# A change to a kernel

A Trainium2 kernel in raw Bass. Each change is traced through the code before it is run; then its result is given, and at the end why.

## The inputs

From the reference program:

~~~python
kernel_name = 'mk_sandwich_d1_jaxref_r4_2397e0'
~~~

The reference program's inputs, by name, type and shape:

~~~text
L0_attn_h_t: float32 [4, 2048, 512]
L0_attn_Wc: float32 [512, 128]
L0_attn_bc: float32 [128]
L0_attn_Wcq: float32 [128, 512]
L0_attn_bcq: float32 [512]
L0_attn_Wqr: float32 [128, 256]
L0_attn_bqr: float32 [256]
L0_attn_Wckv: float32 [512, 128]
L0_attn_bckv: float32 [128]
L0_attn_Wck: float32 [128, 512]
L0_attn_bck: float32 [512]
L0_attn_Wkr: float32 [512, 256]
L0_attn_bkr: float32 [256]
L0_attn_Wv: float32 [128, 512]
L0_attn_bv: float32 [512]
L0_attn_Wo: float32 [512, 512]
L0_attn_bo: float32 [512]
L0_ffn_gate_w: float32 [64, 512]
L0_ffn_gate_up_proj: float32 [64, 512, 384]
L0_ffn_down_proj: float32 [64, 192, 512]
L0_ffn_shared_gate_w: float32 [384, 512]
L0_ffn_shared_up_w: float32 [384, 512]
L0_ffn_shared_down_w: float32 [512, 384]
~~~

## The kernel

This version passes the check below. Parts that the changes do not touch are left out, as marked.

~~~python
from contextlib import ExitStack
import numpy as np
import concourse.bass as bass
from concourse import mybir
F32 = mybir.dt.float32
F32R = mybir.dt.float32r
BF16 = mybir.dt.bfloat16
I32 = mybir.dt.int32
U32 = mybir.dt.uint32
ALU = mybir.AluOpType
ACT = mybir.ActivationFunctionType
AX = mybir.AxisListType
P = 128
T = 4 * 2048
NT = T // P
D = 512
KD = D // P
H = 16
DH = 32
DR = 16
DQ = DH + DR
HS = 64
DC = 128
SCALE = 1.0 / float(np.sqrt(DQ))
E = 64
TOPK = 6
CAP = 128
I = 192
SI = 384
EPS = 1e-5
B4 = 4
NBLK = P // (2 * B4)
BIG = 1.0e30
PI = I // 2
NW = 4
G = 2
GU = SI + E // 2
C_ID, C_TRI, C_NEG, C_IOTA, C_ROW, C_TILE, C_MISS, C_END = np.cumsum([0, P, P, B4, P, 1, 1, 1]).tolist()
def constants():
    c = np.zeros((P, C_END), np.float32)
    p = np.arange(P)
    c[:, C_ID:C_ID + P] = np.eye(P)
    c[:, C_TRI:C_TRI + P] = p[:, None] <= p[None, :]
    c[:, C_NEG:C_NEG + B4] = np.where((p[:, None] // H) % B4 == np.arange(B4), 0.0, -BIG)
    c[:, C_IOTA:C_IOTA + P] = p[None, :]
    c[:, C_ROW] = p
    c[:, C_TILE] = P * p
    c[:, C_MISS] = P - T - p
    return c
class Count:
    def __init__(self, sem, per, total, n=1, place=0):
        self.sem, self.per, self.total, self.n, self.place = sem, per, total, n, place
    def at(self, t, k=None):
        k = self.per if k is None else k
        if not isinstance(t, int):
            return t * (self.per // self.n) + (k - self.place * self.per // self.n)
        m = (t - self.place) // self.n
        return min(max(m * self.per + k, 0) if m >= 0 else 0, self.total // self.n * self.per)
def settle(eng):
    eng.nop(nofuse=True)
def layer_kernel(nc, x, cst, w_lat, b_lat, w_q, b_q, w_ck, b_ck, w_v, b_v, w_o, b_o,
                 w_gu, w_sd, w_eg, w_ed, out):
    x1_d = nc.dram_tensor("x1_scratch", (T, D), F32).ap()
    xf_d = nc.dram_tensor("xf_scratch", (T + CAP, D + E), F32).ap()
    acc_d = [nc.dram_tensor(f"acc_scratch{n}", (T + CAP, D), F32).ap() for n in range(2)]
    h_d = nc.dram_tensor("h_scratch", (T, SI), F32).ap()
    v_d = nc.dram_tensor("v_scratch", (2, P, D), F32).ap()
    o_d = nc.dram_tensor("o_scratch", (2, P, D), F32).ap()
    rank_d = nc.dram_tensor("rank_scratch", (NT, E, P), BF16).ap()
    with ExitStack() as ctx:
        def sb(name, shape, dt=F32):
            return ctx.enter_context(nc.sbuf_tensor(name, shape, dt))
        with ExitStack() as early:
            wlat, wq, wck, wv = (early.enter_context(nc.sbuf_tensor(name, shape, F32R)) for name, shape in (
# ... lines 75 to 77 left out
        w_in = [Count(ctx.enter_context(nc.semaphore(f"w_in{n}")), 32, E, NW, n) for n in range(NW)]
        w1_d = w_eg.rearrange("e (p c) n -> (e p) (c n)", c=KD)
        w2_d = w_ed.rearrange("e (p c) n -> (e p) (c n)", c=2)
        def load_expert(sp, e, place):
            a, b = ((w1_d[e * P:(e + 1) * P, :], w2_d[e * PI:(e + 1) * PI, :]) if isinstance(e, int) else
                    (w1_d[bass.ts(e, P), :], w2_d[bass.ts(e, PI), :]))
            sp.dma_start(w1[:, place].rearrange("p c n -> p (c n)"), a).then_inc(w_in[place].sem, 16)
            sp.dma_start(w2[0:PI, place].rearrange("p c n -> p (c n)"), b).then_inc(w_in[place].sem, 16)
# ... lines 86 to 88 left out
        ranks_in = ctx.enter_context(nc.semaphore("ranks_in"))
# ... lines 90 to 92 left out
def group(ap):
    return ap.rearrange("(g p r) d -> (g p) (r d)", p=P, r=G)
def token_pipeline(nc, x, cst, w_lat, b_lat, w_q, b_q, w_ck, b_ck, w_v, b_v, w_o, b_o, w_gu,
                   x1_d, xf_d, h_d, acc_d, v_d, o_d, rank_d, wlat, wq, wck, wv, load_expert, c, tri, all_ranks, ranks_in):
    ctx = ExitStack()
    with ctx:
        def sb(name, shape, dt=F32):
            return ctx.enter_context(nc.sbuf_tensor(name, shape, dt))
        def sem(name):
            return ctx.enter_context(nc.semaphore(name))
        def count(name, per=1, n=1, place=0):
            return Count(sem(name), per, NT, n, place)
        bank = [ctx.enter_context(nc.psum_tensor(f"bank{n}", [P, 512], F32)) for n in range(2, 8)]
        score_ps = ctx.enter_context(nc.psum_tensor("score_ps", [P, 1024], F32))
        b2, b3, b4, b5, b6, b7 = (b[:] for b in bank)
        s0, s1 = score_ps[:, 0:512], score_ps[:, 512:1024]
        rank_ps = s1[0:E, 0:P]
        ident = c[:, C_ID:C_ID + P]
        mhalf = sb("mhalf", [P, 1])
        wo = sb("wo", [P, 2, KD, D], F32R)
        wgu = sb("wgu", [P, 2, KD, 2 * GU], F32R)
        blat = sb("blat", [P, 512])
        bq = sb("bq", [P, H * DQ])
        bck = sb("bck", [P, D])
        bv = sb("bv", [P, D])
        bo = sb("bo", [P, D])
        xin = sb("xin", [P, 2, D])
        xn = sb("xn", [P, D])
        xT = sb("xT", [P, 2, KD, P], F32R)
        lat = sb("lat", [P, 2 * DC])
        latT = sb("latT", [P, 2, 2, 2, P], F32R)
        q = sb("q", [P, H, HS])
        k = sb("k", [P, 2, H, HS])
        v = sb("v", [P, D])
        vbd = sb("vbd", [P, 2, NBLK, 2, DH])
        qT_all = sb("qT", [P, P, H])
        kT_all = sb("kT", [P, P, H])
        qT, kT = qT_all[0:DQ], kT_all[0:DQ]
        prob = sb("prob", [P, NBLK, B4, H])
        probT = sb("probT", [P, 8, P])
        o = sb("o", [P, D])
        oin = sb("oin", [P, D])
        oT = sb("oT", [P, 2, KD, P], F32R)
        y = sb("y", [P, D])
# ... lines 137 to 153 left out
        srec = sb("srec", [P, NBLK])
        lg = sb("lg", [P, E + 2])
        top = sb("top", [P, 8])
        rep = sb("rep", [P, 8])
        lgr = sb("lgr", [P, E + 2])
        ntop = sb("ntop", [P, 1])
        ex = sb("ex", [P, E])
        esum = sb("esum", [P, 1])
        erec = sb("erec", [P, 1])
        chosen = sb("chosen", [P, E], BF16)
        rank = sb("rank", [E, 2, P], BF16)
        qs, ks = qT_all[:].rearrange("p t h -> p (t h)"), kT_all[:].rearrange("p t h -> p (t h)")
        vs = vbd[:].rearrange("p a n b d -> p (a n b d)")
        ps, pts = prob[:].rearrange("p n t h -> p (n t h)"), probT[:].rearrange("p n t -> p (n t)")
        parts = [(qs[:, 512 * n:512 * n + 512], wlat, n, w_lat[n * P:(n + 1) * P, :]) for n in range(KD)]
        parts += [(ks[:, 0:H * DQ], wq, 0, w_q), (ks[:, 768:1280], wck, 0, w_ck), (ks[:, 1280:1792], wv, 0, w_v)]
        parts += [(vs[:, D * n:D * n + D], wo, n, w_o[n * P:(n + 1) * P, :]) for n in range(KD)]
        parts += [(stage, wgu, n, w_gu[n * P:(n + 1) * P, :])
                  for n, stage in enumerate((ps[:, 0:2 * GU], pts[:, 0:2 * GU], qs[:, 0:2 * GU], qs[:, 1024:1024 + 2 * GU]))]
        SPLIT_BEFORE = {13: 4, 14: 4}
        PART_AT = [-1] * 4 + [0] * 9 + [1] * 2
        consts_in = sem("consts_in")
# ... lines 176 to 179 left out
        part_lo = sem("part_lo")
        scratch_init = sem("scratch_init")
        zeroed = sem("zeroed")
# ... lines 183 to 186 left out
        v_in = [count(f"v_in{n}", 32, 2, n) for n in range(2)]
# ... lines 188 to 215 left out
        a_pT = count("a_pT", 2)
# ... lines 217 to 223 left out
        d_latT = count("d_latT")
        d_oT = count("d_oT")
        d_xfT = count("d_xfT")
        d_y = count("d_y")
        d_lat = count("d_lat", 2)
        d_q = count("d_q", 2)
        d_k = count("d_k")
        d_v = count("d_v")
        d_s = count("d_s", 9)
        d_pv = count("d_pv")
        d_h = count("d_h", 4)
        d_r = count("d_r", 9)
        g_rstd = [count(f"g_rstd{n}", 2) for n in range(3)]
        g_x1 = count("g_x1")
        block = ctx.enter_context(nc.Block())
        FIRST, LOOP, LAST = -2, 8, NT + 6
        REST = NT - 2
        PAIRS = (REST - LOOP) // 2
        assert LOOP + 2 * PAIRS == REST
        def active(t):
            return not isinstance(t, int) or 0 <= t < NT
        def pipeline(eng, iteration):
            for i in range(FIRST, LOOP):
                iteration(i, i % 2)
            with eng.Fori(0, PAIRS) as r:
                for u in range(2):
                    iteration(r * 2 + (LOOP + u), (LOOP + u) % 2)
            for i in range(REST, LAST):
                iteration(i, i % 2)
        def rows(ap, t):
            return ap[t * P:(t + 1) * P, :] if isinstance(t, int) else ap[bass.ts(t, P), :]
        @block.sync
        def _(sp):
# ... lines 257 to 259 left out
            for n, (stage, _, _, src) in enumerate(parts):
                if n in SPLIT_BEFORE:
                    sp.wait_ge(part_lo, SPLIT_BEFORE[n])
                sp.dma_start(stage, src).then_inc(part_in[n], 16)
                if n == KD - 1:
                    sp.dma_start(blat[:], b_lat.partition_broadcast(P)).then_inc(latent_bias_in, 16)
            def load_ranks(a, b):
                sp.dma_start(all_ranks[a:b].rearrange("n e t -> n (e t)"),
                             rank_d[a:b].rearrange("n e t -> n (e t)")).then_inc(ranks_in, 16)
            def iteration(i, par):
                if active(i - 3):
                    sp.wait_ge(d_pv.sem, d_pv.at(i - 3))
                    sp.wait_ge(o_in.sem, o_in.at(i - 5))
                    dst = o_d[1 - par].rearrange("(c g b t) (h d) -> g b (t h) c d", c=8, g=2, b=2, h=H)
                    src = o[:].rearrange("p (c b d) -> p b c d", c=8, b=2)
                    for g in range(2):
                        for b in range(2):
                            sp.dma_start(dst[g, b], src[64 * g:64 * g + 64, b]).then_inc(o_out.sem, 16)
                    sp.wait_ge(o_out.sem, o_out.at(i - 3))
                    sp.wait_ge(pe_oT.sem, pe_oT.at(i - 4))
# ... lines 280 to 284 left out
                if isinstance(i, int) and i == FIRST:
                    sp.wait_ge(zeroed, 2)
                    sp.dma_start(xf_d[T:T + CAP, :], zero[:]).then_inc(scratch_init, 16)
                    for a in acc_d:
# ... lines 289 to 297 left out
                if active(i - 5):
                    for a in acc_d:
                        sp.dma_start(rows(a, i - 5), zero[:, 0:D]).then_inc(acc_out.sem, 16)
                if active(i - 6):
                    sp.wait_ge(a_rank.sem, a_rank.at(i - 6))
                    settle(sp)
                    dst = rank_d[i - 6] if isinstance(i, int) else rank_d[bass.ds(i - 6, 1)].rearrange("o e t -> (o e) t")
                    sp.dma_start(dst, rank[:, par, :]).then_inc(rank_out[par].sem, 16)
                if isinstance(i, int) and i == 1:
                    sp.wait_ge(zeroed, 3)
                if active(i - 1):
                    sp.wait_ge(d_v.sem, d_v.at(i - 1))
                    sp.wait_ge(v_in[1 - par].sem, v_in[1 - par].at(i - 3))
                    sp.dma_start(v_d[1 - par], v[:]).then_inc(v_out.sem, 16)
                    sp.wait_ge(v_out.sem, v_out.at(i - 1))
                    settle(sp)
                    sp.wait_ge(pe_pv.sem, pe_pv.at(i - 3))
                    settle(sp)
                    src = v_d[1 - par].rearrange("(cg b t) (j d) -> b (t j) cg d", cg=NBLK, b=2, j=H)
                    for b in range(2):
                        sp.dma_start(vbd[64 * b:64 * b + 64, 1 - par, :, b, :], src[b]).then_inc(v_in[1 - par].sem, 16)
                if active(i - 5):
                    sp.wait_ge(d_r.sem, d_r.at(i - 5))
                    settle(sp)
                    sp.dma_start(rows(xf_d, i - 5), xf[:, 1 - par, :]).then_inc(xf_out[1 - par].sem, 16)
                    sp.wait_ge(d_h.sem, d_h.at(i - 5))
                    settle(sp)
                    sp.dma_start(rows(h_d, i - 5), h[:]).then_inc(h_out.sem, 16)
                if isinstance(i, int) and i == NT + 2:
                    for n in range(2):
# ... lines 328 to 343 left out
        def _(pe):
            pe.wait_ge(consts_in, 16)
            pe.wait_ge(cast_done, 1)
            def transposes(dst, srcs, done):
                for n, s in enumerate(srcs):
                    last = nc.tensor.transpose(dst[0:s.shape[1], n * P:(n + 1) * P], s, ident)
                last.then_inc(done.sem, 1)
            def product(dst, lhs, rhs, low, t, done):
                for n, (a, b) in enumerate(zip(lhs, rhs)):
                    nc.tensor.matmul(dst, a[:, 0], b[:, 0], start=(n == 0), stop=False)
                    nc.tensor.matmul(dst, a[:, 0], b[:, 1], start=False, stop=False)
                pe.wait_ge(low.sem, low.at(t))
                for n, (a, b) in enumerate(zip(lhs, rhs)):
                    last = nc.tensor.matmul(dst, a[:, 1], b[:, 0], start=False, stop=(n == len(lhs) - 1))
                last.then_inc(done.sem, 1)
            def turn(src, done, n, dst):
                transposes(dst, [src[:, 2 * m:2 * m + 2, :].rearrange("p h d -> p (h d)")
                                 for m in range(4 * n, 4 * n + 4)], done)
            def scores(blocks):
                for blk in blocks:
                    for g in range(2):
                        t0 = (blk // 2) * 16 + g * 8 + (blk % 2) * B4
                        last = nc.tensor.matmul(score_ps[64 * g:64 * g + 64, blk * 64:blk * 64 + 64],
                                                qT[:, t0:t0 + B4, :].rearrange("p t h -> p (t h)"),
                                                kT[:, t0:t0 + B4, :].rearrange("p t h -> p (t h)"),
                                                start=True, stop=True)
                return last
            def iteration(i, par):
# ... lines 372 to 378 left out
                if isinstance(i, int) and i == 0:
                    pe.wait_ge(part_lo, KD)
                if isinstance(i, int) and i == 1:
                    pe.wait_ge(part_lo, KD + 3)
                if isinstance(i, int) and i == 2:
                    pe.wait_ge(part_lo, len(parts))
                if active(i):
                    pe.wait_ge(a_xT.sem, a_xT.at(i))
                    pe.wait_ge(d_q.sem, d_q.at(i - 2))
                    product(b5, [xT[:, :, n, :] for n in range(KD)], [wlat[:, :, n, :] for n in range(KD)], d_xT, i, pe_lat)
                if active(i - 5):
                    pe.wait_ge(d_ln[2].sem, d_ln[2].at(i - 5))
                    pe.wait_ge(a_pT.sem, a_pT.at(i - 3, 1))
                    transposes(s0, [xf[:, 1 - par, n * P:(n + 1) * P] for n in range(KD)], pe_xfT)
                if active(i - 2):
                    pe.wait_ge(d_k.sem, d_k.at(i - 2))
                    pe.wait_ge(d_lat.sem, d_lat.at(i - 2))
                    pe.wait_ge(a_qT.sem, a_qT.at(i - 2, 2))
                    turn(k[:, par], pe_kT, 0, b3)
                    pe.wait_ge(d_xT.sem, d_xT.at(i))
                    turn(k[:, par], pe_kT, 1, b2)
                if active(i - 1):
# ... lines 401 to 408 left out
                            d_xfT, i - 5, pe_gu)
                if active(i - 5):
                    pe.wait_ge(d_pv.sem, d_pv.at(i - 3))
                    product(b4[:, 0:GU], [xfT[:, :, n, :] for n in range(KD)], [wgu[:, :, n, GU:] for n in range(KD)],
                            d_xfT, i - 5, pe_gu)
                if active(i - 2):
                    pe.wait_ge(a_kT.sem, a_kT.at(i - 2))
                    pe.wait_ge(d_xfT.sem, d_xfT.at(i - 5))
                    pe.wait_ge(a_pT.sem, a_pT.at(i - 3))
                    settle(pe)
                    scores(range(0, NBLK // 2)).then_inc(pe_s.sem, 1)
                if active(i - 3):
                    pe.wait_ge(o_in.sem, o_in.at(i - 3))
                    pe.wait_ge(a_kT.sem, a_kT.at(i - 2, 2))
                    transposes(b3, [oin[:, n * P:(n + 1) * P] for n in range(KD)], pe_oT)
                if active(i - 2):
                    pe.wait_ge(a_rank.sem, a_rank.at(i - 6))
                    settle(pe)
                    scores(range(NBLK // 2, NBLK)).then_inc(pe_s.sem, 1)
                if active(i - 1):
                    pe.wait_ge(d_h.sem, d_h.at(i - 5))
# ... lines 430 to 457 left out
                if active(i - 5):
                    pe.wait_ge(d_r.sem, d_r.at(i - 5, 7))
                    pe.wait_ge(a_pT.sem, a_pT.at(i - 2))
                    nc.tensor.matmul(rank_ps, chosen[:], tri[:], start=True, stop=True).then_inc(pe_rank.sem, 1)
                if active(i - 2):
                    pe.wait_ge(a_pT.sem, a_pT.at(i - 2))
                    pe.wait_ge(d_q.sem, d_q.at(i - 1, 1))
                    pe.wait_ge(v_in[par].sem, v_in[par].at(i - 2))
                    settle(pe)
                    for n in range(8):
                        for g in range(2):
                            last = nc.tensor.matmul(b4[64 * g:64 * g + 64, n * 64:n * 64 + 64],
                                                    probT[:, n, 64 * g:64 * g + 64],
                                                    vbd[:, par, 2 * n + g].rearrange("p b d -> p (b d)"),
                                                    start=True, stop=True)
                    last.then_inc(pe_pv.sem, 1)
            pipeline(pe, iteration)
        @block.scalar
        def _(act):
            def split(i):
                for n, (stage, w, m, _) in enumerate(parts):
                    if PART_AT[n] == i:
                        act.wait_ge(part_in[n], 16)
                        nc.scalar.copy(w[:, 0, m, :], stage).then_inc(part_hi, 1)
            def copy(dst, src, done):
                nc.scalar.copy(dst, src).then_inc(done.sem, 1)
            def iteration(i, par):
                def spread(dst, src, done, n):
                    dv = dst.rearrange("p t (m a) -> p a m t", a=2)
                    for a in range(2):
                        copy(dv[:, a, 4 * n:4 * n + 4, :],
                             src[64 * a:64 * a + DQ, :].rearrange("p (m t) -> p m t", t=P), done)
                if isinstance(i, int) and i == 0:
                    for dst, src in ((bq, b_q), (bck, b_ck), (bv, b_v), (bo, b_o)):
                        act.dma_start(dst[:], src.partition_broadcast(P)).then_inc(biases_in, 16)
                if isinstance(i, int) and i in PART_AT:
                    split(i)
                if isinstance(i, int) and i == 2:
                    act.wait_ge(part_lo, len(parts))
                if active(i - 2):
                    act.wait_ge(pe_s.sem, pe_s.at(i - 3))
# ... lines 499 to 548 left out
        def _(dve):
            nc.vector.memset(zero[:], 0.0).then_inc(zeroed, 1)
            nc.vector.memset(q[:], 0.0)
            nc.vector.memset(k[:], 0.0)
# ... lines 553 to 555 left out
            nc.vector.memset(rep[:, 6:7], -1.0e38)
            nc.vector.memset(rep[:, 7:8], -2.0e38).then_inc(zeroed, 1)
            dve.wait_ge(consts_in, 16)
            nc.vector.tensor_copy(tri[:], c[:, C_TRI:C_TRI + P]).then_inc(cast_done, 1)
            dve.wait_ge(zeroed, 2)
            dve.wait_ge(cast_done, 1)
            def split(i):
                for n, (stage, w, m, _) in enumerate(parts):
                    if PART_AT[n] == i:
                        dve.wait_ge(part_hi, n + 1)
                        nc.vector.tensor_tensor(w[:, 1, m, :], stage, w[:, 0, m, :].bitcast(F32),
                                                ALU.subtract).then_inc(part_lo, 1)
            def stats(n, src, t):
                nc.vector.bn_stats(st[n][:], src).then_inc(d_ln[n].sem, 1)
                dve.wait_ge(d_ln[n].sem, d_ln[n].at(t, 1))
                dve.wait_ge(g_rstd[n].sem, g_rstd[n].at(t - 1))
                settle(dve)
                nc.vector.bn_aggr(mv[n][:], st[n][:]).then_inc(d_ln[n].sem, 1)
            def normalise(n, dst, src, t):
                dve.wait_ge(g_rstd[n].sem, g_rstd[n].at(t))
                nc.vector.tensor_scalar(dst, src, mv[n][:, 0:1], rstd[n][:, 0:1], ALU.subtract,
                                        ALU.mult).then_inc(d_ln[n].sem, 1)
            def low_part(dst, src, done):
                nc.vector.tensor_tensor(dst[:, 1].rearrange("p k t -> p (k t)"), src,
                                        dst[:, 0].bitcast(F32).rearrange("p k t -> p (k t)"),
                                        ALU.subtract).then_inc(done.sem, 1)
            def gated(i, n, b):
                dve.wait_ge(a_th.sem, a_th.at(i - 5, n + 1))
                dve.wait_ge(h_out.sem, h_out.at(i - 6))
                nc.vector.scalar_tensor_tensor(th[:, n, :], th[:, n, :], 1.0, b[:, 0:I], ALU.add,
                                               ALU.mult).then_inc(d_h.sem, 1)
                if n == 0:
                    dve.wait_ge(a_gate.sem, a_gate.at(i - 6))
                    dve.wait_ge(d_r.sem, d_r.at(i - 6))
                nc.vector.tensor_copy(lg[:, n * 32:n * 32 + 32], b[:, 2 * I:GU]).then_inc(d_r.sem, 1)
                dve.wait_ge(d_h.sem, d_h.at(i - 5, 2 * n + 1))
                nc.vector.scalar_tensor_tensor(h[:, n * I:(n + 1) * I], th[:, n, :], 0.5, b[:, I:2 * I], ALU.mult,
                                               ALU.mult).then_inc(d_h.sem, 1)
            def iteration(i, par):
                if active(i + 1):
# ... lines 596 to 631 left out
                if active(i - 5):
# ... lines 633 to 635 left out
                    dve.wait_ge(d_r.sem, d_r.at(i - 5, 3))
                    nc.vector.tensor_scalar(ntop[:], top[:, 0:1], -1.0, None, ALU.mult).then_inc(d_r.sem, 1)
                    nc.vector.tensor_copy(rep[:, 0:TOPK], top[:, 0:TOPK]).then_inc(d_r.sem, 1)
                    dve.wait_ge(d_r.sem, d_r.at(i - 5, 5))
# ... lines 640 to 688 left out
                if active(i - 1):
                    dve.wait_ge(pe_k.sem, pe_k.at(i - 1))
                    nc.vector.tensor_tensor(k[:, 1 - par, :, 0:DH], b6[:].rearrange("p (h d) -> p h d", d=DH),
                                            bck[:].rearrange("p (h d) -> p h d", d=DH), ALU.add).then_inc(d_k.sem, 1)
                if active(i - 3):
                    dve.wait_ge(g_x1.sem, g_x1.at(i - 4))
# ... lines 695 to 698 left out
                if active(i - 5):
                    dve.wait_ge(a_gate.sem, a_gate.at(i - 5))
                    nc.vector.reciprocal(erec[:], esum[:]).then_inc(d_r.sem, 1)
                    dve.wait_ge(d_r.sem, d_r.at(i - 5, 8))
                    nc.vector.tensor_scalar(xf[:, 1 - par, D:D + E], ex[:], erec[:, 0:1], None, ALU.mult).then_inc(d_r.sem, 1)
                if active(i - 2):
                    dve.wait_ge(a_exp.sem, a_exp.at(i - 2))
                    nc.vector.tensor_reduce(ssum[:], prob[:].rearrange("p n t h -> p n (t h)"), AX.X,
                                            ALU.add).then_inc(d_s.sem, 1)
                    dve.wait_ge(d_s.sem, d_s.at(i - 2, 8))
                    dve.wait_ge(d_pv.sem, d_pv.at(i - 3))
                    nc.vector.reciprocal(srec[:], ssum[:]).then_inc(d_s.sem, 1)
                if active(i - 2):
                    dve.wait_ge(pe_pv.sem, pe_pv.at(i - 2))
                    dve.wait_ge(o_out.sem, o_out.at(i - 3))
                    dve.wait_ge(d_s.sem, d_s.at(i - 2))
                    nc.vector.tensor_tensor(o[:].rearrange("p (n d) -> p n d", d=DH),
                                            b4[:].rearrange("p (n d) -> p n d", d=DH),
                                            srec[:].unsqueeze(2).broadcast_to([P, NBLK, DH]), ALU.mult).then_inc(d_pv.sem, 1)
            pipeline(dve, iteration)
        @block.gpsimd
        def _(pool):
            pool.wait_ge(zeroed, 2)
            def root(n, t):
                pool.wait_ge(d_ln[n].sem, d_ln[n].at(t, 2))
                settle(pool)
                nc.gpsimd.tensor_scalar(ve[n][:], mv[n][:, 1:2], EPS, None, ALU.add).then_inc(g_rstd[n].sem, 1)
                pool.wait_ge(g_rstd[n].sem, g_rstd[n].at(t, 1))
                nc.gpsimd.tensor_tensor(rstd[n][:], ve[n][:], mhalf[:], ALU.pow).then_inc(g_rstd[n].sem, 1)
            def iteration(i, par):
                if active(i + 1):
                    root(0, i + 1)
                if active(i - 4):
                    root(2, i - 4)
                if isinstance(i, int) and i == 0:
                    pool.wait_ge(part_lo, 11)
                    nc.gpsimd.memset(vbd[:], 0.0).then_inc(zeroed, 1)
                if active(i - 3):
                    root(1, i - 3)
                    pool.wait_ge(d_ln[1].sem, d_ln[1].at(i - 3))
                    pool.wait_ge(xres_in.sem, xres_in.at(i - 3))
                    pool.wait_ge(x1_out.sem, x1_out.at(i - 4))
                    pool.wait_ge(d_ln[2].sem, d_ln[2].at(i - 4))
                    nc.gpsimd.tensor_tensor(x1[:], yn[:], xres[:], ALU.add).then_inc(g_x1.sem, 1)
            pipeline(pool, iteration)
def experts_and_norm(nc, w1, w2, w_in, load_expert, xf_d, h_d, acc_d, x1_d, w_sd, out, c, tri, rank, ranks_in):
    with ExitStack() as ctx:
        def sb(name, shape, dt=F32):
            return ctx.enter_context(nc.sbuf_tensor(name, shape, dt))
        def count(name, per=1, n=1, place=0):
            return Count(ctx.enter_context(nc.semaphore(name)), per, E, n, place)
        rowsT_ps, hidT_ps, out_ps, ends_ps = (ctx.enter_context(nc.psum_tensor(f"e_ps{n}", [P, 512], F32))[:]
                                             for n in range(4))
        gu_bank = [ctx.enter_context(nc.psum_tensor(f"e_gu{n}", [P, 512], F32))[:] for n in range(2)]
        gu_ps = [b[:, 0:2 * I] for b in gu_bank]
        find_ps = [ctx.enter_context(nc.psum_tensor(f"e_find{n}", [P, 256], F32))[:] for n in range(2)]
        ident, iota, row, tile, miss_at = (c[:, n:n + w] for n, w in ((C_ID, P), (C_IOTA, CAP), (C_ROW, 1), (C_TILE, 1),
                                                                      (C_MISS, 1)))
# ... lines 757 to 782 left out
        NR = 8
# ... lines 784 to 790 left out
        setup = ctx.enter_context(nc.semaphore("setup"))
# ... lines 792 to 808 left out
        def tiles(name, per=1):
            return Count(ctx.enter_context(nc.semaphore(name)), per, NT)
        def groups(name, per=1, n=1, place=0):
            return Count(ctx.enter_context(nc.semaphore(name)), per, NG, n, place)
        NG = NT // G
        wsd_in = ctx.enter_context(nc.semaphore("wsd_in"))
        wsd_hi = ctx.enter_context(nc.semaphore("wsd_hi"))
        wsd_lo = ctx.enter_context(nc.semaphore("wsd_lo"))
        ready = ctx.enter_context(nc.semaphore("f_ready"))
# ... lines 818 to 830 left out
        FIRST, LOOP, LAST = -5, 6, E + 1
        ROUNDS = (E - 5 - LOOP) // NW
        REST = LOOP + ROUNDS * NW
        assert REST + 5 <= E
        def active(e):
            return not isinstance(e, int) or 0 <= e < E
        def pipeline(eng, iteration):
            for j in range(FIRST, LOOP):
                iteration(j, j % NW)
            with eng.Fori(0, ROUNDS) as r:
                for u in range(NW):
                    iteration(r * NW + (LOOP + u), (LOOP + u) % NW)
            for j in range(REST, LAST):
                iteration(j, j % NW)
        def ring(eng, body):
            for u in range(NR):
                body(u, u)
            with eng.Fori(1, NG // NR - 1) as r:
                for u in range(NR):
                    body(r * NR + u, u)
            for u in range(NR):
                body(NG - NR + u, u)
        def rows(ap, t):
            return ap[t * P:(t + 1) * P, :] if isinstance(t, int) else ap[bass.ts(t, P), :]
        @block.sync
        def _(sp):
            with sp.Fori(1, E // NW) as r:
                for u in range(NW):
                    sp.wait_ge(e_out.sem, e_out.at((r - 1) * NW + u))
                    settle(sp)
                    load_expert(sp, r * NW + u, u)
            def load_hidden(g, u):
                sp.dma_start(hid_rows[:, u], rows(group(h_d), g)).then_inc(h_in[u].sem, 16)
            def load_residual(g, u):
                sp.dma_start(res[:, u], rows(group(x1_d), g)).then_inc(res_in[u].sem, 16)
            def load_routed(g, u):
                for dst, a in zip((acc[:, u], acc2[u]), acc_d):
                    sp.dma_start(dst, rows(group(a[0:T, :]), g)).then_inc(acc_in[u].sem, 16)
            sp.dma_start(wsd_raw[:], w_sd.rearrange("(c p) n -> p c n", p=P)).then_inc(wsd_in, 16)
            for u in range(NR):
                load_hidden(u, u)
                load_residual(u, u)
            for n in range(2):
                sp.wait_ge(added[n].sem, added[n].at(E - 2 + n))
            for u in range(NR):
                load_routed(u, u)
            def refill(g, u):
                if not isinstance(g, int) or g + NR < NG:
                    sp.wait_ge(p_hT.sem, p_hT.at(g * 2 + 1))
                    settle(sp)
                    load_hidden(g + NR, u)
                    sp.wait_ge(g_sum.sem, g_sum.at(g))
                    settle(sp)
                    load_routed(g + NR, u)
                    sp.wait_ge(out_done[u].sem, out_done[u].at(g))
                    settle(sp)
                    load_residual(g + NR, u)
            ring(sp, refill)
        @block.tensor
        def _(pe):
            pe.wait_ge(ranks_in, 32)
            nc.tensor.matmul(ends_ps[0:NT, 0:E], tri[0:NT, 0:NT], rank[:, :, P - 1], start=True, stop=True).then_inc(setup, 1)
            def of(ap, e):
                return ap[:, e, :] if isinstance(e, int) else ap[:, bass.ds(e, 1), :].rearrange("n o t -> n (o t)")
            def iteration(j, place):
                par = place % 2
                if active(j):
# ... lines 898 to 900 left out
                    for n in range(KD):
                        last = nc.tensor.matmul(gu_ps[par], xgT[:, par, n, :], w1[:, place, n, :],
                                                start=(n == 0), stop=(n == KD - 1))
                    last.then_inc(e_gu.sem, 1)
                if active(j - 1):
                    pe.wait_ge(ed_h.sem, ed_h.at(j - 1))
                    pe.wait_ge(ea_hT.sem, ea_hT.at(j - 2))
                    for n in range(2):
                        last = nc.tensor.transpose(hidT_ps[0:PI, n * P:(n + 1) * P],
                                                   hid[:, 1 - par, :].rearrange("p (i c) -> p c i", c=2)[:, n, :],
                                                   ident)
                    last.then_inc(e_hT.sem, 1)
                if active(j + 1):
                    pe.wait_ge(x_got[(place + 1) % NW].sem, x_got[(place + 1) % NW].at(j + 1))
                    pe.wait_ge(ea_xT.sem, ea_xT.at(j))
                    for n in range(KD):
                        last = nc.tensor.transpose(rowsT_ps[:, n * P:(n + 1) * P],
                                                   xg[:, (place + 1) % NW, 0:D].rearrange("p (i c) -> p c i", c=KD)[:, n, :],
                                                   ident)
                    last.then_inc(e_xT.sem, 1)
                if active(j - 1):
                    pe.wait_ge(ea_hT.sem, ea_hT.at(j - 1))
                    pe.wait_ge(ea_out.sem, ea_out.at(j - 2))
                    for n in range(2):
                        last = nc.tensor.matmul(out_ps, hidT[:, n, :], w2[0:PI, (place - 1) % NW, n, :],
                                                start=(n == 0), stop=(n == 1))
                    last.then_inc(e_out.sem, 1)
                if active(j + 4):
                    pe.wait_ge(ed_sel.sem, ed_sel.at(j + 4))
                    pe.wait_ge(ed_idx.sem, ed_idx.at(j + 2))
                    nc.tensor.matmul(find_ps[par][:, 0:P], sel[:], of(rank, j + 4), start=True, stop=True)
                    nc.tensor.matmul(find_ps[par][:, P:P + 3], sel[:], of(base, j + 4), start=True,
                                     stop=True).then_inc(e_find.sem, 1)
            pipeline(pe, iteration)
            def turn(g, u, n):
                pe.wait_ge(h_in[u].sem, h_in[u].at(g))
                pe.wait_ge(v_hT.sem, v_hT.at(g * 2 + (n - 2)))
                for m in range(SI // P):
                    last = nc.tensor.transpose(hT_ps[n][:, m * P:(m + 1) * P],
                                               hid_rows[:, u, n * SI + m * P:n * SI + (m + 1) * P], ident)
                last.then_inc(p_hT.sem, 1)
            def down(g, n):
                pe.wait_ge(s_hT.sem, s_hT.at(g * 2 + n))
                pe.wait_ge(v_y.sem, v_y.at(g * 2 + (n - 2), 1))
                for m in range(SI // P):
                    nc.tensor.matmul(sh_ps[n], hT[:, n, 0, m, :], wsd[:, 0, m, :], start=(m == 0), stop=False)
                    nc.tensor.matmul(sh_ps[n], hT[:, n, 0, m, :], wsd[:, 1, m, :], start=False, stop=False)
                pe.wait_ge(v_hT.sem, v_hT.at(g * 2 + n))
                for m in range(SI // P):
                    last = nc.tensor.matmul(sh_ps[n], hT[:, n, 1, m, :], wsd[:, 0, m, :], start=False,
                                            stop=(m == SI // P - 1))
                last.then_inc(p_sh.sem, 1)
            def body(g, u):
                turn(g, u, 1)
                down(g, 0)
                if not isinstance(g, int) or g + 1 < NG:
                    turn(g + 1, (u + 1) % NR, 0)
                down(g, 1)
# ... lines 959 to 964 left out
        def _(act):
            def iteration(j, place):
                par = place % 2
                if active(j - 1):
                    act.wait_ge(e_hT.sem, e_hT.at(j - 1))
                    act.wait_ge(e_out.sem, e_out.at(j - 2))
                    nc.scalar.copy(hidT[:].rearrange("p c s -> p (c s)"), hidT_ps[0:PI, 0:2 * P]).then_inc(ea_hT.sem, 1)
                if active(j + 1):
                    act.wait_ge(e_xT.sem, e_xT.at(j + 1))
                    act.wait_ge(e_gu.sem, e_gu.at(j - 1))
                    nc.scalar.copy(xgT[:, 1 - par].rearrange("p k s -> p (k s)"), rowsT_ps).then_inc(ea_xT.sem, 1)
                if active(j - 1):
                    act.wait_ge(e_out.sem, e_out.at(j - 1))
                    act.wait_ge(added[1 - par].sem, added[1 - par].at(j - 1 - NW))
                    nc.scalar.copy(eo[:, (place - 1) % NW, :], out_ps).then_inc(ea_out.sem, 1)
                if active(j):
                    act.wait_ge(e_gu.sem, e_gu.at(j))
                    act.wait_ge(ed_h.sem, ed_h.at(j - 2))
                    nc.scalar.activation(tanh[:, par, :], gu_ps[par][:, 0:I], ACT.Tanh, scale=0.5).then_inc(ea_tanh.sem, 1)
                if isinstance(j, int) and j == E - 1:
                    act.wait_ge(wsd_in, 16)
                    nc.scalar.copy(wsd[:, 0], wsd_raw[:]).then_inc(wsd_hi, 1)
            pipeline(act, iteration)
            def high_part(g, n):
                act.wait_ge(p_hT.sem, p_hT.at(g * 2 + n))
                act.wait_ge(p_sh.sem, p_sh.at(g * 2 + (n - 2)))
                nc.scalar.copy(hT[:, n, 0].rearrange("p k t -> p (k t)"), hT_ps[n][:, 0:SI]).then_inc(s_hT.sem, 1)
            def normalise(g, u):
                act.wait_ge(roots.sem, roots.at(g))
                settle(act)
                for n in range(G):
                    dst = acc[:, u, n * D:(n + 1) * D]
                    nc.scalar.activation(dst, dst, ACT.Identity, bias=shift[:, u % 2, n:n + 1],
                                         scale=rstd[:, u % 2, n:n + 1]).then_inc(a_norm.sem, 1)
            def store(g, u):
                act.wait_ge(g_sum.sem, g_sum.at(g))
                settle(act)
                act.dma_start(rows(group(out), g), res[:, u]).then_inc(out_done[u].sem, 16)
            def body(g, u):
                high_part(g, 1)
                if not isinstance(g, int) or g + 1 < NG:
                    high_part(g + 1, 0)
                if not isinstance(g, int) or g > 0:
                    normalise(g - 1, (u - 1) % NR)
                if not isinstance(g, int) or g > 1:
                    store(g - 2, (u - 2) % NR)
            high_part(0, 0)
            ring(act, body)
            normalise(NG - 1, NR - 1)
            for g in range(NG - 2, NG):
                store(g, g % NR)
            for u in range(NR):
                act.wait_ge(out_done[u].sem, out_done[u].at(NG - NR + u))
        @block.vector
        def _(dve):
# ... lines 1020 to 1028 left out
            def column(ap, e):
                return ap[:, e:e + 1] if isinstance(e, int) else ap[:, bass.ds(e, 1)]
            def iteration(j, place):
# ... lines 1032 to 1041 left out
                if active(j):
                    dve.wait_ge(x_got[place].sem, x_got[place].at(j))
                    dve.wait_ge(ed_h.sem, ed_h.at(j - 1))
                    nc.vector.tensor_scalar(gate[:, par:par + 1], column(xg[:, place, D:D + E], j), 0.5, None,
                                            ALU.mult).then_inc(ed_gate.sem, 1)
                    dve.wait_ge(ea_tanh.sem, ea_tanh.at(j))
                    nc.vector.scalar_tensor_tensor(tanh[:, par, :], tanh[:, par, :], 1.0, gu_ps[par][:, 0:I],
                                                   ALU.add, ALU.mult).then_inc(ed_h.sem, 1)
                    dve.wait_ge(ed_h.sem, ed_h.at(j, 1))
                    dve.wait_ge(ed_gate.sem, ed_gate.at(j))
                    dve.wait_ge(e_hT.sem, e_hT.at(j - 2))
                    nc.vector.scalar_tensor_tensor(hid[:, par, :], tanh[:, par, :], gate[:, par:par + 1],
                                                   gu_ps[par][:, I:], ALU.mult, ALU.mult).then_inc(ed_h.sem, 1)
                if active(j + 4):
                    at = find_ps[par]
# ... lines 1057 to 1060 left out
                    nc.vector.tensor_scalar(miss[:], at[:, P + 2:P + 3], -1.0, miss_at, ALU.add,
                                            ALU.mult).then_inc(ed_idx.sem, 1)
                    dve.wait_ge(ed_idx.sem, ed_idx.at(j + 4, 1))
                    nc.vector.tensor_scalar(at[:, 0:P], at[:, 0:P], left[:, 0:1], None, ALU.is_le).then_inc(ed_idx.sem, 1)
# ... lines 1065 to 1069 left out
                if active(j + 5):
# ... lines 1071 to 1075 left out
                    nc.vector.scalar_tensor_tensor(sel[:], iota[0:NT], column(end[:], j + 5), sel[:],
                                                   ALU.is_lt, ALU.mult).then_inc(ed_sel.sem, 1)
                if isinstance(j, int) and j == E - 1:
                    dve.wait_ge(wsd_hi, 1)
                    nc.vector.tensor_tensor(wsd[:, 1], wsd_raw[:], wsd[:, 0].bitcast(F32), ALU.subtract).then_inc(wsd_lo, 1)
            pipeline(dve, iteration)
            def low_part(g, n):
                dve.wait_ge(s_hT.sem, s_hT.at(g * 2 + n))
                nc.vector.tensor_tensor(hT[:, n, 1].rearrange("p k t -> p (k t)"), hT_ps[n][:, 0:SI],
                                        hT[:, n, 0].bitcast(F32).rearrange("p k t -> p (k t)"),
                                        ALU.subtract).then_inc(v_hT.sem, 1)
# ... lines 1087 to 1100 left out
            def body(g, u):
                low_part(g, 1)
                total(g, u, 0)
                if not isinstance(g, int) or g + 1 < NG:
                    low_part(g + 1, 0)
                total(g, u, 1)
# ... lines 1107 to 1109 left out
        def _(pool):
            def iteration(j, place):
                par = place % 2
                if active(j + 3):
                    pool.wait_ge(ed_gidx.sem, ed_gidx.at(j + 3))
                    pool.wait_ge(e_xT.sem, e_xT.at(j - 1))
                    pool.wait_ge(ed_gate.sem, ed_gate.at(j - 1))
                    settle(pool)
                    nc.gpsimd.indirect_dma_start(xg[:, (place + 3) % NW, :], None, xf_d, bass.IndirectOffsetOnAxis(
                        gidx[:, (place + 3) % NW, :].bitcast(U32), 0)).then_inc(x_got[(place + 3) % NW].sem, 16)
                if active(j - 1):
                    pool.wait_ge(ea_out.sem, ea_out.at(j - 1))
                    pool.wait_ge(ed_sidx.sem, ed_sidx.at(j - 1))
                    pool.wait_ge(added[1 - par].sem, added[1 - par].at(j - 3))
                    settle(pool)
                    nc.gpsimd.indirect_dma_start(acc_d[1 - par], bass.IndirectOffsetOnAxis(
                        sidx[:, (place - 1) % NW, :].bitcast(U32), 0), eo[:, (place - 1) % NW, :], None,
                        compute_op=ALU.add).then_inc(added[1 - par].sem, 16)
            pipeline(pool, iteration)
            for n in range(2):
                pool.wait_ge(added[n].sem, added[n].at(E - 2 + n))
            pool.wait_ge(ready, 1)
            def invert(g, u):
                k = u % 2
                pool.wait_ge(v_y.sem, v_y.at(g * 2 + 1))
                pool.wait_ge(a_norm.sem, a_norm.at(g - 2))
                settle(pool)
                nc.gpsimd.tensor_scalar(ve[:], mv[:, k, :, 1], EPS, None, ALU.add).then_inc(roots.sem, 1)
                pool.wait_ge(roots.sem, roots.at(g, 1))
                nc.gpsimd.tensor_tensor(rstd[:, k], ve[:], mhalf[:], ALU.pow).then_inc(roots.sem, 1)
                pool.wait_ge(roots.sem, roots.at(g, 2))
                nc.gpsimd.tensor_tensor(shift[:, k], mv[:, k, :, 0], rstd[:, k], ALU.mult).then_inc(roots.sem, 1)
                pool.wait_ge(roots.sem, roots.at(g, 3))
                settle(pool)
                nc.gpsimd.tensor_scalar(shift[:, k], shift[:, k], -1.0, None, ALU.mult).then_inc(roots.sem, 1)
            def residual(g, u):
                pool.wait_ge(res_in[u].sem, res_in[u].at(g))
                for n in range(G):
                    pool.wait_ge(a_norm.sem, a_norm.at(g, n + 1))
                    settle(pool)
                    r = res[:, u, n * D:(n + 1) * D]
                    nc.gpsimd.tensor_tensor(r, acc[:, u, n * D:(n + 1) * D], r, ALU.add).then_inc(g_sum.sem, 1)
            def body(g, u):
                if not isinstance(g, int) or g > 0:
                    residual(g - 1, (u - 1) % NR)
                invert(g, u)
            ring(pool, body)
            residual(NG - 1, NR - 1)
def kernel(**inputs):
# ... lines 1159 to 1161 left out
    at, ff = (lambda n: a["L0_attn_" + n]), (lambda n: a["L0_ffn_" + n])
# ... lines 1163 to 1177 left out
    args = [nc.dram_tensor(n, v.shape, mybir.dt.from_np(v.dtype), kind="ExternalInput").ap() for n, v in arrays.items()]
    out = nc.dram_tensor("out", (T, D), F32, kind="ExternalOutput").ap()
# ... lines 1180 to 1183 left out
~~~

## The check

Each version is built for the chip and then run in the instruction-level simulator with its race detector on. The run must end, and the outputs must be finite and agree with the reference within bounds. A version can fail by a data race, a semaphore race, a deadlock, NaN or inf, wrong values, a read of memory that it has not written, or a refusal by the build. The simulator fills memory that was never written with NaN and refuses most reads of bytes that still belong to an earlier tile. The race detector takes semaphore waits and drains, with what follows from them, as order. Queue order serves between TensorE's matmuls and transposes, except in the row-tile case below; on another engine it does not order a compute instruction's write after an earlier compute instruction's read, whatever the distance. It also counts as data races, when nothing orders them, two engines on one PSUM bank and 32-partition quadrant, reads included; two matmuls from different row tiles of one tiling mode into one bank and quadrant; and two Pool instructions in which different Q7 cores both read or both write the same 16 partitions, the cores being counted from each operand's start partition. A wait on an engine's compute instruction covers its earlier compute instructions. Most reads of SBUF or PSUM bytes last written under another tensor's name are refused, padding included.

## Change 1, to the kernel above

~~~diff
--- before.py
+++ after.py
@@ -124,7 +124,8 @@
         q = sb("q", [P, H, HS])
         k = sb("k", [P, 2, H, HS])
         v = sb("v", [P, D])
-        vbd = sb("vbd", [P, 2, NBLK, 2, DH])
+        v_all = sb("vbd", [P, 4 * D])
+        vbd = v_all[:, 0:2 * D].rearrange("p (a n d) -> p a n d", a=2, d=DH)
         qT_all = sb("qT", [P, P, H])
         kT_all = sb("kT", [P, P, H])
         qT, kT = qT_all[0:DQ], kT_all[0:DQ]
@@ -163,7 +164,7 @@
         chosen = sb("chosen", [P, E], BF16)
         rank = sb("rank", [E, 2, P], BF16)
         qs, ks = qT_all[:].rearrange("p t h -> p (t h)"), kT_all[:].rearrange("p t h -> p (t h)")
-        vs = vbd[:].rearrange("p a n b d -> p (a n b d)")
+        vs = v_all[:]
         ps, pts = prob[:].rearrange("p n t h -> p (n t h)"), probT[:].rearrange("p n t -> p (n t)")
         parts = [(qs[:, 512 * n:512 * n + 512], wlat, n, w_lat[n * P:(n + 1) * P, :]) for n in range(KD)]
         parts += [(ks[:, 0:H * DQ], wq, 0, w_q), (ks[:, 768:1280], wck, 0, w_ck), (ks[:, 1280:1792], wv, 0, w_v)]
@@ -304,7 +305,7 @@
                     dst = rank_d[i - 6] if isinstance(i, int) else rank_d[bass.ds(i - 6, 1)].rearrange("o e t -> (o e) t")
                     sp.dma_start(dst, rank[:, par, :]).then_inc(rank_out[par].sem, 16)
                 if isinstance(i, int) and i == 1:
-                    sp.wait_ge(zeroed, 3)
+                    sp.wait_ge(part_lo, KD + 3 + KD)
                 if active(i - 1):
                     sp.wait_ge(d_v.sem, d_v.at(i - 1))
                     sp.wait_ge(v_in[1 - par].sem, v_in[1 - par].at(i - 3))
@@ -315,7 +316,7 @@
                     settle(sp)
                     src = v_d[1 - par].rearrange("(cg b t) (j d) -> b (t j) cg d", cg=NBLK, b=2, j=H)
                     for b in range(2):
-                        sp.dma_start(vbd[64 * b:64 * b + 64, 1 - par, :, b, :], src[b]).then_inc(v_in[1 - par].sem, 16)
+                        sp.dma_start(vbd[64 * b:64 * b + 64, 1 - par], src[b]).then_inc(v_in[1 - par].sem, 16)
                 if active(i - 5):
                     sp.wait_ge(d_r.sem, d_r.at(i - 5))
                     settle(sp)
@@ -465,11 +466,13 @@
                     pe.wait_ge(v_in[par].sem, v_in[par].at(i - 2))
                     settle(pe)
                     for n in range(8):
-                        for g in range(2):
-                            last = nc.tensor.matmul(b4[64 * g:64 * g + 64, n * 64:n * 64 + 64],
-                                                    probT[:, n, 64 * g:64 * g + 64],
-                                                    vbd[:, par, 2 * n + g].rearrange("p b d -> p (b d)"),
-                                                    start=True, stop=True)
+                        for b in range(2):
+                            for g in range(2):
+                                h = (b + g) % 2
+                                last = nc.tensor.matmul(b4[64 * g:64 * g + 64, n * 64 + h * DH:n * 64 + h * DH + DH],
+                                                        probT[64 * h:64 * h + 64, n, 64 * g:64 * g + 64],
+                                                        vbd[64 * h:64 * h + 64, par, 2 * n + g],
+                                                        start=True, stop=True)
                     last.then_inc(pe_pv.sem, 1)
             pipeline(pe, iteration)
         @block.scalar
@@ -730,9 +733,6 @@
                     root(0, i + 1)
                 if active(i - 4):
                     root(2, i - 4)
-                if isinstance(i, int) and i == 0:
-                    pool.wait_ge(part_lo, 11)
-                    nc.gpsimd.memset(vbd[:], 0.0).then_inc(zeroed, 1)
                 if active(i - 3):
                     root(1, i - 3)
                     pool.wait_ge(d_ln[1].sem, d_ln[1].at(i - 3))
~~~

### Trace

1. The diff, hunk by hunk.
- Hunk 1: the tensor "vbd" becomes `v_all` [P, 2048]; `vbd` is now a view of columns 0:1024 as [P, 2, 16, 32].
- Hunk 2: `vs`, the staging area of `w_o`, becomes `v_all[:]`.
- Hunk 3: the sync queue at `i == 1` waits on `part_lo` ≥ 11 in place of `zeroed` ≥ 3.
- Hunk 4: each V load writes `vbd[64b:64b+64, 1-par]`, with no `b` column index; `v_in` increments are unchanged.
- Hunk 5: the probability-times-V product into `b4` goes from 16 matmuls with 128 contraction rows to 32 matmuls with 64; operands are `probT` and `vbd`; `pe_pv` rises on the last.
- Hunk 6: the GpSimd wait on `part_lo` ≥ 11, the memset of `vbd` and its `zeroed` increment are removed.

2. Space and shapes. NBLK = 128 // 8 = 16. The old tensor held 2·16·2·32 = 2048 fp32 per partition, and 4·D = 2048, so SBUF use is equal at 8 KiB. The view factors 1024 = 2·n·32 with n = 16 = NBLK. Slot `a` covers columns 512a to 512a+511. The tensor name stays "vbd", so staged weights and V data are written under one name.

3. Staging. `parts` indices 7 to 10 are `vs[:, D*n:D*n+D]` for n = 0..3, columns 0 to 2047, all within `v_all`. Parts 7 and 8 overlap the two `vbd` slots. Could the first V load overwrite weights still being read? `part_lo` rises by one per part in `split` on VectorE, in part order, after `dve.wait_ge(part_hi, n + 1)`, which covers ScalarE's copy of the same stage. `KD + 3 + KD` = 11 means parts 0 to 10 are complete, the same constant that GpSimd used. The first V load is at i = 1, below the new wait on the same queue. `sp.wait_ge(part_lo, KD + 3 + KD)` closes it.

4. Can the new wait stall? `PART_AT` gives parts 0..3 at i = -1 and parts 4..12 at i = 0. The sync queue issues every part load before its pipeline, so `part_lo` reaches 11 without anything from sync iteration 1. The old path already ran through the same count by way of the memset. All increments come from one engine, so only the eleventh meets the wait.

5. The removed block. It took away one wait (`part_lo` ≥ 11 on GpSimd) and the third `zeroed` increment. The printed waits that remain are `zeroed` ≥ 2 on sync, VectorE and GpSimd, met by the two VectorE memsets that increment it. GpSimd's later printed work touches `ve`, `rstd` and `x1`, none of them staging areas, so the lost wait guarded only the memset. Other waits on `zeroed` could lie in the left-out parts of `iteration`; they are not judged.

6. The V load. `src[b]` is [(t j) = 64, cg = 16, d = 32]; `vbd[64b:64b+64, 1-par]` is [64, 16, 32]. The shapes agree, and the two loads fill all 128 partitions of the slot. Two loads give 32 per tile, matching `count(f"v_in{n}", 32, 2, n)`. At i = 1, par = 1, slot 0 takes tile 0. TensorE reads it at i = 2, par = 0, after `v_in[0].at(0)` = 32. At i = 2 slot 1 takes tile 1, read at i = 3 after `v_in[1].at(1)` = 32. At i = 33 slot 0 takes tile 32 after `pe_pv.at(30)` = 31, which covers the last reader of that slot. The last load is i = 64, tile 63, slot 1. Every byte read is loaded first, so no zero padding is needed.

7. Values. The old matmul contracted 128 rows against a block-diagonal operand: output columns n·64 + h·32 took rows 64h to 64h+63 only, since load `b` wrote column block `b`. The new matmul with index h computes exactly that block from `probT[64h:64h+64, n, 64g:64g+64]` and `vbd[64h:64h+64, par, 2n+g]`. For each n, (b, g) = (0,0), (0,1), (1,0), (1,1) gives (h, g) = (0,0), (1,1), (1,0), (0,1): all four blocks. Each has `start=True`, which clears written-bits but not data, and nothing accumulates, so the arithmetic matches if the writes land.

8. Legality. The stationary operand is [64, 64] fp32 in SBUF, the moving one [64, 32] fp32 in SBUF, both starting at partition 64h; the output is [64, 32] fp32 PSUM starting at partition 64g. The Trainium skill, "TensorE: Matmul & The Clock Gate", states that the row position of a tile comes from where the two operands start and the column position from where the output starts, at 0, 32, 64 or 96. These operands fit that rule, with tile position (64h, 64g).

9. Neighbours on TensorE. The old 16 matmuls all spanned 128 rows, a single row position. The new ones use two row tiles, 0 and 64, in one 64×64 tiling. `b4` is one [P, 512] fp32 tensor, 2 KiB per partition, one bank. For n = 0:
- first: row tile 0, partitions 0–63 (quadrants 0, 1), columns 0:32
- second: row tile 64, partitions 64–127 (quadrants 2, 3), columns 32:64
- third: row tile 64, partitions 0–63, columns 32:64
- fourth: row tile 0, partitions 64–127, columns 0:32

10. Does the swizzle `h = (b + g) % 2` keep row tiles apart? Adjacent matmuls land in different quadrants: first and second do, second and third do, third and fourth do, and the fourth against the first of n = 1 does. The first and third do not: both write quadrants 0 and 1 of bank `b4`, from row tiles 0 and 64. The second and fourth do the same in quadrants 2 and 3. The third of n = 0 and the first of n = 1 repeat it, and so on to n = 7, columns 448:512.

11. Is anything ordering the first and third? All waits and `settle(pe)` stand above `for n in range(8)`. Inside the loop there is no wait and no drain, and the only increment is `last.then_inc(pe_pv.sem, 1)` after all 32. `settle` is a nop in any case. Only queue order remains, and the check does not accept queue order across row tiles; one matmul in between is neither a semaphore wait nor a drain. The Trainium skill, "PSUM — Partial Sum Buffer", states that different row tiles cannot access one bank at the same time, that software must synchronise them, and that two such writes into one bank and quadrant raise the collision error; it also warns that a different address in the same bank and quadrant still collides. Disjoint columns 0:32 and 32:64 therefore give no cover. This pair is an unordered PSUM bank conflict.

12. Remaining places. VectorE reads `b4` after `pe_pv.at(i - 2)`, raised by the last matmul, and matmuls complete in program order. The waits on `a_pT` and `d_q` above the loop are unchanged. No further fault appears there.

13. Weighing. Space, shapes, the replaced wait, the V loads and the arithmetic all close. The one fault is the pair of step 11, built into the instruction stream and so present on every schedule, first met at i = 2, n = 0, between the first and third matmul into `b4`. Nothing printed stops the build or the run before that point. The forecast is a data race on the PSUM bank.

Verdict before the run: it fails with a data race (chance of passing: 8 in 100).

### Result

The version failed with a data race.

~~~text
PsumBankConflict: PSUM bank conflict (core 0): PE WRITE(bank4) and the earlier PE WRITE(bank4) both use PSUM bank 2, partitions 0-31, and nothing orders them: the earlier instruction is PE instruction #139 and engine PE is only synchronized with PE instructions through #131. PSUM collision: two Tensor Engine matmuls from different row tiles (stationary operands at SBUF partitions 0 and 64, tiling mode 64x64) write the same PSUM bank quadrant (partitions 0-63 and 0-63) without ordering. The PE array runs different row tiles of one tiling mode concurrently; on trn2 this is NRT error 1004 (PSUM_COLLISION) at 4 or more fp32 columns per matmul and silently wrong sums at 1-2 columns.
Prior Instruction I-901 :  PE Matmult out=[dt.float32@bank4_set:[[512, 64], [1, 32]]] in=[dt.float32@vbd_set:[[2048, 64], [1, 32]], dt.float32@probT_set:[[1024, 64], [1, 64]]] start_tensor_calc=True stop_tensor_calc=True tile_size=(64, 64) tile_position=(0, 0) 
Current Instruction I-903 :  PE Matmult out=[dt.float32@bank4_set+32:[[512, 64], [1, 32]]] in=[dt.float32@vbd_set+131072:[[2048, 64], [1, 32]], dt.float32@probT_set+65536:[[1024, 64], [1, 64]]] start_tensor_calc=True stop_tensor_calc=True tile_size=(64, 64) tile_position=(64, 0) 
~~~

## Trying a fix

Steps 10 and 11 found this fault. I-901 and I-903 are the first and third matmuls of n = 0, with `tile_position` (0, 0) and (64, 0). Both write `bank4`, PSUM bank 2, at columns 0 and 32, while PE is synchronized only through #131.

~~~diff
--- before.py
+++ after.py
@@ -223,4 +223,5 @@
         d_ln = [count(f"d_ln{n}", 3) for n in range(3)]
         d_xT = count("d_xT")
+        pe_half = count("pe_half")
         d_latT = count("d_latT")
         d_oT = count("d_oT")
@@ -466,12 +467,15 @@
                     pe.wait_ge(v_in[par].sem, v_in[par].at(i - 2))
                     settle(pe)
-                    for n in range(8):
-                        for b in range(2):
+                    for h in range(2):
+                        for n in range(8):
                             for g in range(2):
-                                h = (b + g) % 2
                                 last = nc.tensor.matmul(b4[64 * g:64 * g + 64, n * 64 + h * DH:n * 64 + h * DH + DH],
                                                         probT[64 * h:64 * h + 64, n, 64 * g:64 * g + 64],
                                                         vbd[64 * h:64 * h + 64, par, 2 * n + g],
                                                         start=True, stop=True)
+                        if h == 0:
+                            last.then_inc(pe_half.sem, 1)
+                            pe.wait_ge(pe_half.sem, pe_half.at(i - 2))
+                            settle(pe)
                     last.then_inc(pe_pv.sem, 1)
             pipeline(pe, iteration)
~~~

Row tile 0 writes its 16 blocks, and the wait on `pe_half` covers them all before row tile 64 writes its 16, so only one row tile is in the bank at a time. The count rises once per tile and `at(i - 2)` asks for tile + 1, which the preceding matmul supplies. The risks are one more semaphore and an unprinted wait on the removed third `zeroed` increment; both look small. Chance of passing: 88 in 100.

The patched version stopped with an error in the simulator.

~~~text
RuntimeError: Attempt to wait on semaphore #190 f_g_sum but uncleared and last updated by g_x1
~~~

### A second try, on top of the first

The first try's cause stands unrefuted, but its patch fell short: it added a semaphore, and that disturbed the numbering. No bank conflict is reported, yet the run stopped. The message says that `f_g_sum`, the second phase's semaphore #190, is waited on while uncleared and last updated by `g_x1`, a semaphore of `token_pipeline`. The extra `pe_half` is created before `g_x1` and so likely moved `g_x1` onto #190; the numbering code is not printed. The repair can order the two row tiles without another semaphore. `pe_pv` serves: it rises once per tile today, as `pe_pv.at(30)` = 31 in step 6 shows. Given two increments per tile, `at(t, 1)` = 2t + 1 marks row tile 0 done, and every printed `pe_pv.at(t)` becomes 2t + 2, the end of both.

~~~diff
--- before.py
+++ after.py
@@ -223,5 +223,5 @@
         d_ln = [count(f"d_ln{n}", 3) for n in range(3)]
         d_xT = count("d_xT")
-        pe_half = count("pe_half")
+        pe_pv = Count(pe_pv.sem, 2, NT)
         d_latT = count("d_latT")
         d_oT = count("d_oT")
@@ -475,6 +475,6 @@
                                                         start=True, stop=True)
                         if h == 0:
-                            last.then_inc(pe_half.sem, 1)
-                            pe.wait_ge(pe_half.sem, pe_half.at(i - 2))
+                            last.then_inc(pe_pv.sem, 1)
+                            pe.wait_ge(pe_pv.sem, pe_pv.at(i - 2, 1))
                             settle(pe)
                     last.then_inc(pe_pv.sem, 1)
~~~

The number of semaphores returns to that of the passing kernel. `pe_pv` gets 2 increments for each of 64 tiles, 128 in all, and its printed waits on sync and VectorE scale through `at`. The wait between the row tiles asks for 2t + 1, which the first half supplies, so it cannot stall. The remaining risk is a left-out wait on `pe_pv` with an explicit count, or on the third `zeroed` increment. Chance of passing: 89 in 100.

The patched version passed the check.

The run confirms that waiting for row tile 0 before row tile 64 clears the conflict, in the simulator; the patched version was not run on a chip. The patch cures the fault and keeps the half-size `vbd`. It gives up all overlap of the two row tiles, including in different quadrants. How semaphores are numbered stays a guess. No run tested `settle(pe)` alone. No other printed place needs mending.

## Why change 1 failed

The Trainium skill, "PSUM — Partial Sum Buffer", gives the deciding rule: matmuls from different row tiles of one tiling mode into one bank and quadrant need synchronisation, disjoint columns included. The original matmuls spanned all 128 rows, one row tile, so queue order sufficed.

The first try met a second fault, of its own making: a semaphore number that an earlier semaphore has raised must be cleared before it is waited on under a new name.

By that page a chip is harmed too: overlapping writes raise error 1004 at 4 or more fp32 columns, and these have 32 (not run).

The trace in hindsight. Steps 9 to 11 decided it, and they hold: the row tiles and quadrants, the pairing of the first matmul with the third, and the missing wait or drain. Step 5 left waits on `zeroed` in left-out lines unjudged. The failing run stops at the conflict and does not settle that; the patched version also lacks the memset and keeps the new `part_lo` wait, which settles it in the simulator. The trace named no second fault, and the change had none that a run showed: the semaphore error came with the first try's patch.

To carry over. When a change splits a 128-row contraction into row tiles, list every matmul's row tile, PSUM bank and quadrants, and compare all unsynchronised pairs, not only neighbours. Disjoint columns and queue order do not separate two row tiles of one tiling mode in one bank and quadrant. Before a repair adds a semaphore, look whether an existing count can carry the order.
